# A change to a kernel

A Trainium2 kernel in raw Bass. Each change is traced through the code before it is run; then its result is given, and at the end why.

## The inputs

The reference program's inputs, by name, type and shape:

~~~text
x: float32 [1, 2048, 256]
ctx_2048: float32 [1, 1601, 512]
mask_S_fk1: float32 [2048]
mask_S_fk0: float32 [2048]
L0_xattn_Wq: float32 [256, 1024]
L0_xattn_Wk: float32 [512, 1024]
L0_xattn_Wv: float32 [512, 1024]
L0_xattn_Wo: float32 [1024, 256]
L0_xattn_bo: float32 [256]
L0_xattn_token_indices_A: int32 [2]
L0_xattn_token_indices_B: int32 [2]
L1_xattn_wq: float32 [256, 256]
L1_xattn_wk: float32 [512, 64]
L1_xattn_wv: float32 [512, 64]
L1_xattn_wo: float32 [256, 256]
L1_xattn_norm_w: float32 [256]
L2_xattn_Wq: float32 [256, 1024]
L2_xattn_Wk: float32 [512, 1024]
L2_xattn_Wv: float32 [512, 1024]
L2_xattn_Wo: float32 [1024, 256]
L2_xattn_bo: float32 [256]
L2_xattn_token_indices_A: int32 [2]
L2_xattn_token_indices_B: int32 [2]
L3_xattn_Wq: float32 [256, 1024]
L3_xattn_Wk: float32 [512, 1024]
L3_xattn_Wv: float32 [512, 1024]
L3_xattn_Wo: float32 [1024, 256]
L3_xattn_bo: float32 [256]
L3_xattn_token_indices_A: int32 [2]
L3_xattn_token_indices_B: int32 [2]
~~~

## The kernel

This version passes the check below. Parts that the changes do not touch are left out, as marked.

~~~python
from contextlib import ExitStack
import numpy as np
import concourse.bass as bass
from concourse import mybir
from concourse.alu_op_type import AluOpType as ALU
F32 = mybir.dt.float32
F32R = mybir.dt.float32r
I32 = mybir.dt.int32
ACT = mybir.ActivationFunctionType
AX = mybir.AxisListType
P128 = 128
BIG, HEADS, D = 3, 16, 64
GROUPS, D1 = 4, 16
ROUNDS = HEADS // GROUPS
NQ, NK, C, CC = 2048, 1601, 256, 512
PAIRS = HEADS // 2
QT, KT = NQ // P128, -(-NK // P128)
KREST = NK - (KT - 1) * P128
KP = NK + 1
KCH = [(0, 402), (402, 400), (802, 400), (1202, 400)]
JQ = NQ // 512
CT, CCT = C // P128, CC // P128
SUNITS = QT * len(KCH)
SUPPRESS, SCALE, EPS = 20.0, 0.125, 1e-5
NROWS = 5
NONE = 4096
SCALE1 = D1 ** -0.5
QD = 32
MROW = 3 * QD + D1
NP = 7
HU = KT * JQ
QITEMS = PAIRS * JQ
SROWS = D + 4
MXROW = SROWS
NSTG = 11
S_FROM, S_TO = 7, 23
ROW_ITEM = S_TO + 1
QUADS = BIG * PAIRS // 4
NW = BIG * PAIRS + 2
def rows_of(t):
    return KREST if t == KT - 1 else P128
def words(ap):
    return ap.bitcast(F32)
def part(n, j, parts=4):
    return range(n * j // parts, n * (j + 1) // parts)
PV = [range(t, min(t + 2, KT)) for t in range(0, KT, 2)]
STEPS = len(PV)
ROW_STEP = STEPS - 2
BEFORE_ROW = sum(len(PV[g + 1]) for g in range(ROW_STEP)) * JQ
def units(h, g):
    ahead = 0 if g + 1 < STEPS else 1
    return [(ahead, t, j) for t in PV[(g + 1) % STEPS] for j in range(JQ)] if h + ahead < HEADS else []
def s_tiles(h, g, u):
    if g >= ROW_STEP:
        v = u + (JQ * len(PV[ROW_STEP + 1]) if g > ROW_STEP else 0)
        return 2, (part(SUNITS, v, HU) if h + 2 < HEADS else range(0))
    v = JQ * sum(len(PV[i + 1]) for i in range(g)) + u
    if h + 1 >= HEADS:
        return 1, range(0)
    return 1, (part(SUNITS, v, BEFORE_ROW) if h == 0 else part(SUNITS, HU - BEFORE_ROW + v, HU))
def q_tiles(q):
    return part(SUNITS, q - S_FROM, S_TO - S_FROM) if S_FROM <= q < S_TO else range(0)
def o_item(h, g, u):
    if h % 2 == 1 and h >= 3 and g < 2 and u % 2 == 0:
        return 4 * g + u // 2
    return None
def takes_row(h, g, u):
    return g == ROW_STEP and u == 0 and h + 1 < HEADS
def takes_sums(h, g):
    return g == 1 and h > 0
def dve_tiles(h):
    return [1, 2] if h + 1 < HEADS else [1, 2] + list(range(5, KT - 2))
def pool_tiles(h):
    return list(range(3, KT if h + 1 < HEADS else 5))
def z_banks(H):
    return H + H // HEADS
def adds_before(tiles, H):
    return sum(2 * len(tiles(i % HEADS)) for i in range(H))
def group_o_item(h, g, u):
    return 4 * g + u // 2 if h % GROUPS == 1 and h > GROUPS and g < 2 and u % 2 == 0 else None
def group_q_item(h, g, u):
    return 2 * g + u // 4 if h % GROUPS == 2 and h + GROUPS < HEADS + 2 and g < 2 and u % 4 == 1 else None
# ... lines 83 to 104 left out
RING = ring_order()
RING_AT = {k: i for i, k in enumerate(RING)}
DVE_AT = {}
# ... lines 108 to 110 left out
def before_order():
    out = [("x", i, 0) for i in range(QT // 2)] + [("c", t, 0) for t in range(KT)]
    out += [("k", m, c) for m in range(2) for c in range(4)] + [("g", i, 0) for i in range(4)]
    for qd in range(QUADS):
        out += [("v", qd, t) for t in range(KT)]
        out += [("k", 2 + 4 * qd + i, c) for i in range(4) for c in range(4)]
    return out
# ... lines 118 to 133 left out
GRING = group_order()
GRING_AT = {k: i for i, k in enumerate(GRING)}
GDVE_AT = {}
# ... lines 137 to 139 left out
BEFORE = before_order()
BEFORE_AT = {k: i for i, k in enumerate(BEFORE)}
def attention_layers(nc, a):
    with ExitStack() as ctx:
        base = 16512
        def at(name, shape, offset, dt=F32):
            return nc.alloc_sbuf_tensor_at(name, shape, dt, offset=offset)
        def sem(name):
            return ctx.enter_context(nc.semaphore(name))
        def dram(name, shape):
            return nc.dram_tensor(name, shape, F32, kind="Internal").ap()
# ... lines 151 to 170 left out
        QS = [at(f"QS{b}", [128, NQ], o + 8192 * b, F32R) for b in range(3)]
        o += 3 * 8192
        QX = [at(f"QX{b}", [128, NQ], o + 8192 * b, F32R) for b in range(2)]
        o += 2 * 8192
        KS = [at(f"KS{b}", [128, KP], o + 6432 * b, F32R) for b in range(3)]
# ... lines 176 to 178 left out
        KX = [at(f"KX{b}", [128, KP], o + 6432 * b, F32R) for b in range(2)]
# ... lines 180 to 182 left out
        P = at("P", [128, NP, JQ, 512], o)
# ... lines 184 to 186 left out
        PG = [at(f"PG{i}", [128, 512], o + 2048 * i) for i in range(NP * JQ)]
# ... lines 188 to 198 left out
        On = at("On", [128, NQ], o)
        o += 8192
        Oraw = at("Oraw", [128, 2, 512], o)
        Zs = at("Zs", [128, 512], o + 4096)
        R4 = at("R4", [128, 512], o + 6144)
        Z2 = at("Z2", [128, 2, 512], o + 4096)
        R = at("R", [128, 2, 512], o + 8192)
# ... lines 206 to 240 left out
        KG = [KS[1], KX[0], KS[0], KX[1]]
        GQ = [QX[0], QX[1], QS[2]]
# ... lines 243 to 250 left out
        def bank(name):
            return ctx.enter_context(nc.psum_tensor(name, [128, 512], F32))
        ST = [bank(f"ST{i}") for i in range(3)]
        SS = [bank(f"SS{i}") for i in range(3)]
        OA, OB = bank("OA"), bank("OB")
        OAB = [OA, OB]
        PB = ST + SS + [OA, OB]
        GS = SS + [OB]
        GB = [ST[0], ST[1], OA, OB]
# ... lines 260 to 289 left out
        pe_out, dve_out, d_out = sem("pe_out"), sem("dve_out"), sem("d_out")
        gd_k, gd_wq, gd_wo = sem("gd_k"), sem("gd_wq"), sem("gd_wo")
        act_sq, pe_sq, dve_var = sem("act_sq"), sem("pe_sq"), sem("dve_var")
        dve_inv, act_rms, g_xq = sem("dve_inv"), sem("act_rms"), sem("g_xq")
        pool_ones, dve_sel = sem("pool_ones"), sem("dve_sel")
        gpe_q, gact_q, gpe_o = sem("gpe_q"), sem("gact_q"), sem("gpe_o")
        gd_q, gd_m = [sem(f"gd_q{b}") for b in range(3)], sem("gd_m")
        gpe_s, gdve_ss = sem("gpe_s"), sem("gdve_ss")
        gdve_m, gpe_m = sem("gdve_m"), sem("gpe_m")
        gpe_st, gact_p, gpe_pv = sem("gpe_st"), sem("gact_p"), sem("gpe_pv")
        gact_o, gpe_z = sem("gact_o"), sem("gpe_z")
        gact_z, gdve_r = sem("gact_z"), sem("gdve_r")
        gpool_on = sem("gpool_on")
        def wait(eng, s, value):
            if value > 0:
                eng.wait_ge(s, value)
        def wait_bank(eng, at):
            if at < len(PB):
                return
            kind, n, c = BEFORE[at - len(PB)]
            if kind == "x":
                eng.wait_ge(act_set, n + 1)
            elif kind == "c":
                eng.wait_ge(dve_cl, n + 1 if n < KT - 1 else KT + 1)
            elif kind == "g":
# ... lines 315 to 321 left out
        def wait_ring(eng, at):
            if at < len(SS):
                return
            kind, n, i = RING[at - len(SS)]
            if kind == "z":
                eng.wait_ge(act_z, z_banks(n) + i + 1)
            else:
                eng.wait_ge(dve_ss, DVE_AT[kind, n, i])
        def wait_group_ring(eng, at):
            if at < len(GS):
                return
            kind, n, i = GRING[at - len(GS)]
            if kind == "z":
                eng.wait_ge(gact_z, n + 1)
            else:
                eng.wait_ge(gdve_ss, GDVE_AT[kind, n, i])
        def wait_group_q(eng, rnd):
            for h in range(GROUPS * rnd, GROUPS * rnd + GROUPS):
                eng.wait_ge(gd_q[h % 3], 64 * (h // 3 + 1))
        def wait_added(eng, H, t):
            if t == 0:
                t = 1
            wait(eng, dve_a, added_by(dve_tiles, H, t))
            wait(eng, pool_a, added_by(pool_tiles, H, t))
        def added_by(tiles, H, t):
            mine = tiles(H % HEADS)
            return adds_before(tiles, H) + 2 * (mine.index(t) + 1) if t in mine else 0
        def k_stored(m):
            return 32 + 64 * (m // 2) if m % 2 == 0 else 64 * (m // 2)
        def slot(H, t):
            return (KT * (H % HEADS) + t) % NP
        def s_loaded(H):
            return sum(16 * (7 if i % HEADS == 0 else 4) for i in range(H % 3, H + 1, 3))
        def r_spread(H):
            return 128 * (H + 1 - (H + 1) // HEADS)
        def q_stored(l, q):
            return 16 * (l * len(range(q % NSTG, QITEMS, NSTG)) + q // NSTG + 1)
        block = ctx.enter_context(nc.Block())
        @block.sync
        def _(sp):
# ... lines 362 to 374 left out
            def load_wk(m):
                src = (a["gwk"], a["gwv"])[m] if m < 2 else a["wk"][m - 2, :, :, :]
                sp.dma_start(wk_raw[m % 2][:, :, :], src[:, :, :]).then_inc(d_wk[m % 2], 16)
            def load_wv(u):
                sp.dma_start(wv_raw[u % 2][:, :, :], a["wv"][u, :, :, :]).then_inc(d_wv[u % 2], 16)
            def load_wq(l, r):
                sp.dma_start(words((wqh, wql)[r][:, :, :, :]), dWq[l, r, :, :, :, :]).then_inc(d_wq, 16)
            def load_wq_raw(n):
                sp.dma_start(wq_raw[n % 2][:, :, :], a["wq"][n, :, :, :]).then_inc(d_wqr[n % 2], 16)
# ... lines 384 to 416 left out
            def next_wk(m):
                if m + 4 < NW:
                    sp.wait_ge(dve_wk, m + 3)
                    load_wk(m + 4)
# ... lines 421 to 454 left out
            def load_head_k(H):
                b, n = H % 3, H // 2
                sp.dma_start(words(KS[b][0:D, :]), dK[n, H % 2, 0, :, :]).then_inc(d_s[b], 16)
                sp.dma_start(words(KS[b][D:D + NROWS, :]), dExt[H // HEADS, :, :]).then_inc(d_s[b], 16)
            def load_head_b(H):
                sp.dma_start(words(QS[H % 3][D:SROWS, :]), dBias.rearrange("m r q -> (m r) q")).then_inc(d_s[H % 3], 16)
            def load_head_kx(H):
                sp.dma_start(words(KX[H % 2][:, :]), dK[H // 2, H % 2, :, :, :].rearrange("r d k -> (r d) k"))\
                    .then_inc(d_x[H % 2], 16)
            def wait_q(H):
                for q in range(JQ * (H // 2 % PAIRS), JQ * (H // 2 % PAIRS) + JQ):
                    sp.wait_ge(d_q[q % NSTG], q_stored(H // HEADS, q))
            def load_head_q(H):
                e = H % 2 * D
                sp.dma_start(words(QS[H % 3][0:D, :]), dQ[H // 2, 1, e:e + D, :]).then_inc(d_s[H % 3], 16)
            def load_head_qx(H):
                e = H % 2 * D
                for r in range(2):
                    sp.dma_start(words(QX[H % 2][r * D:r * D + D, :]), dQ[H // 2, r, e:e + D, :]).then_inc(d_x[H % 2], 16)
            def load_v(n):
                sp.dma_start(Vp[n % 2][:, :, :], dV[n, :, :, :]).then_inc(d_v[n % 2], 16)
            def load_wo(n):
                sp.dma_start(wo[n % 2][:, :], a["wo"][n, :, :]).then_inc(d_wo[n % 2], 16)
            def max_row(H):
                sp.wait_ge(dve_ss, DVE_AT["m", H, 0])
                sp.dma_start(words(QS[H % 3][MXROW:MXROW + 1, :]).rearrange("o (t p) -> o t p", p=128),
                             words(mrow[:, :])).then_inc(d_m, 16)
            def spread(H):
                sp.wait_ge(dve_r, z_banks(H) + 1)
                wait(sp, pool_on, 4 * H)
                for j in range(JQ):
                    for half in range(2):
                        r = 64 * (j % 2) + 32 * half
                        sp.dma_start(R[r:r + 32, j // 2, :], R4[32 * j:32 * j + 32, :]).then_inc(d_r, 16)
            def q_phase(l):
# ... lines 490 to 500 left out
                for q in range(QITEMS):
                    n = QITEMS * l + q
                    sp.wait_ge(pool_ql, n + 1)
                    sp.dma_start(dQ[n0 + q // JQ, :, :, q % JQ * 512:q % JQ * 512 + 512].rearrange("r d q -> d r q"),
                                 words(stq[q % NSTG][:, :, :])).then_inc(d_q[q % NSTG], 16)
                    if q == 10 and l == 0:
                        load_head_kx(0)
                    if q == 13:
                        wait_q(H0)
                        load_head_qx(H0)
                    if q == 16 and l == 0:
                        load_head_k(1)
                        load_head_b(1)
                    if q == 18:
                        load_head_q(H0 + 1)
                    if q == 22 and l == 0:
                        load_v(0)
                    if q == ROW_ITEM:
# ... lines 519 to 534 left out
            def head(l, h):
# ... lines 536 to 552 left out
                if h + 2 < HEADS:
                    wait_q(H + 2)
                    load_head_qx(H + 2)
                if h % 2 == 1 and H + 4 < end:
                    sp.wait_ge(pe_pv, KT * (H + 1))
                    load_v(H // 2 + 2)
                if h % 2 == 1 and h >= 3 and H + 2 < end:
                    sp.wait_ge(pe_o, 8 * (H // 2))
                    load_wo(H // 2 + 1)
            def stack(to, hi, lo, order, done):
                for i, r in enumerate(order):
                    rows = QD if i < 3 else D1
                    src = (hi, lo)[r]
                    sp.dma_start(words(to[i * QD:i * QD + rows, :]), src[0:rows, :]).then_inc(done, 16)
            def group_q(h):
                g = h % GROUPS
                if g == 0:
                    sp.wait_ge(gdve_ss, GDVE_AT["q", h // GROUPS, JQ - 1])
                q = slice(g * QD, g * QD + QD)
                stack(GQ[h % 3], words(Q4hi[q, :]), words(Q4lo[q, :]), (0, 1, 0, 1), gd_q[h % 3])
            def group_max(h):
                sp.wait_ge(gdve_ss, GDVE_AT["m", h, 0])
                sp.dma_start(words(GQ[h % 3][MROW:MROW + 1, :]).rearrange("o (t p) -> o t p", p=128),
                             words(mrow[:, :])).then_inc(gd_m, 16)
            def group_layer():
                sp.wait_ge(pe_st, HU * HEADS)
                sp.dma_start(gwq[:, :, :], a["gwq"][0, :, :, :]).then_inc(gd_wq, 16)
                sp.dma_start(gwo[:, :], a["gwo"][0, :, :]).then_inc(gd_wo, 16)
                sp.wait_ge(pool_ones, GROUPS)
                for g in range(GROUPS):
                    k = slice(g * QD, g * QD + QD)
                    stack(KG[g], dKG[0, k, :], dKG[1, k, :], (0, 0, 1, 1), gd_k)
                for h in range(3):
                    group_q(h)
                group_max(0)
                for h in range(HEADS):
                    if h + 1 < HEADS:
                        group_max(h + 1)
                    if h % GROUPS == 0 and h + GROUPS < HEADS:
                        sp.wait_ge(gpe_q, h + GROUPS)
                        sp.dma_start(gwq[:, :, :], a["gwq"][h // GROUPS + 1, :, :, :]).then_inc(gd_wq, 16)
                    if h % GROUPS == 1 and h > GROUPS:
                        sp.wait_ge(gpe_o, 8 * (h // GROUPS))
                        sp.dma_start(gwo[:, :], a["gwo"][h // GROUPS, :, :]).then_inc(gd_wo, 16)
                    if h == HEADS - 3:
                        sp.wait_ge(gpe_q, 4 * ROUNDS)
                        for r in range(2):
                            load_wq(1, r)
                        for n in range(PAIRS, PAIRS + 2):
                            load_v(n)
                            load_wo(n)
                    sp.wait_ge(gpe_st, (h + 1) * HU)
                    if h + 3 < HEADS:
                        group_q(h + 3)
                    if h == HEADS - 4:
                        load_head_k(HEADS)
                    if h == HEADS - 3:
                        load_head_kx(HEADS)
                    if h == HEADS - 2:
                        load_head_k(HEADS + 2)
                for b in range(3):
                    sp.wait_ge(gd_q[b], 64 * len(range(b, HEADS, 3)))
                for H in range(HEADS, HEADS + 3):
                    load_head_b(H)
                load_head_kx(HEADS + 1)
                sp.wait_ge(gpe_o, 8 * ROUNDS)
                load_head_k(HEADS + 1)
            for l in range(BIG):
                q_phase(l)
                for h in range(HEADS):
                    head(l, h)
                if l == 0:
                    group_layer()
            for t in range(0, QT, 4):
                sp.wait_ge(dve_out, t + 4)
                sp.dma_start(a["out"][t * 128:(t + 4) * 128, :].rearrange("(t p) c -> p t c", p=128),
                             x_out[:, t:t + 4, :]).then_inc(d_out, 16)
            sp.wait_ge(d_out, 16 * QT // 4)
        @block.gpsimd
        def _(gp):
# ... lines 633 to 642 left out
            gp.wait_ge(act_g, 4)
            gp.memset(Vg[:, :, :].rearrange("p t (g d) -> p (t g) d", g=GROUPS)[:, :, D1:QD], 1.0).then_inc(pool_vg, 1)
            def divide(H, j):
                c, r, e = j // 2, slice(64 * (j % 2), 64 * (j % 2) + 64), H % 2
                if H % HEADS == HEADS - 1:
                    gp.wait_ge(dve_r, z_banks(H) + c + 1)
                else:
                    gp.wait_ge(d_r, r_spread(H))
                gp.wait_ge(act_o, 2 * H + c + 1)
                wait(gp, pe_o, 8 * (H // 2))
                wait(gp, pool_on, 4 * H + j)
                gp.tensor_tensor(On[64 * e:64 * e + 64, j * 512:(j + 1) * 512], Oraw[r, c, :], R[r, c, :], ALU.mult)\
                    .then_inc(pool_on, 1)
            def head(H):
                first = adds_before(pool_tiles, H)
                for t in range(3, KT):
                    k = rows_of(t)
                    if H % HEADS > 0 and t in (7, 8, 9, 10):
                        gp.wait_ge(pool_a, first + 2 * min(t - 3, len(pool_tiles(H % HEADS))))
                        divide(H - 1, t - 7)
                        gp.wait_ge(pool_on, 4 * H - 3 + t - 7)
                    if t not in pool_tiles(H % HEADS):
                        continue
                    for c in range(2):
                        q = slice(2 * c, 2 * c + 2)
                        out = acc[H % 2][0:k, q, :]
                        gp.wait_ge(act_p, HU * H + JQ * t + 2 * c + 2)
                        if t == 3:
                            gp.wait_ge(dve_a, added_by(dve_tiles, H, 2) - 1 + c)
                        else:
                            gp.wait_ge(pool_a, first + 2 * (t - 4) + c + 1)
                        gp.tensor_tensor(out, out, P[0:k, slot(H, t), q, :], ALU.add).then_inc(pool_a, 1)
            def group_divide(h):
                g = h % GROUPS
                gp.wait_ge(gdve_r, h + 1)
                if g == 0 and h > 0:
                    gp.wait_ge(gpe_o, 8 * (h // GROUPS))
                for j in range(JQ):
                    q = slice(j * QD, j * QD + QD)
                    gp.tensor_tensor(On[g * QD:g * QD + QD, j * 512:(j + 1) * 512], Oraw[q, h % 2, :], R[q, h % 2, :],
                                     ALU.mult).then_inc(gpool_on, 1)
            def group_layer():
                gp.wait_ge(pe_st, HU * HEADS)
                gp.wait_ge(pool_on, 4 * HEADS)
                for k in KG:
                    gp.memset(words(k[3 * QD:4 * QD, :]), 1.0).then_inc(pool_ones, 1)
                for h in range(HEADS):
                    group_divide(h)
            for l in range(BIG):
                for n in range(QITEMS * l, QITEMS * (l + 1)):
                    i = n % QITEMS % NSTG
                    gp.wait_ge(act_qw, n + 1)
# ... lines 695 to 703 left out
        def _(pe):
# ... lines 705 to 723 left out
            def project_k(m):
                pe.wait_ge(dve_wk, m + 1)
                for c, (o, w) in enumerate(KCH):
                    at, b, k = BEFORE_AT["k", m, c], m % 2, slice(o, o + w)
                    wait_bank(pe, at)
                    bank = PB[at % 8][:, 0:w]
                    for ct in range(CCT):
                        pe.matmul(bank, wkh[b][:, ct, :], ch[:, ct, k], start=ct == 0, stop=False)
                        pe.matmul(bank, wkh[b][:, ct, :], cl[:, ct, k], start=False, stop=False)
                        last = pe.matmul(bank, wkl[b][:, ct, :], ch[:, ct, k], start=False, stop=ct == CCT - 1)
                    last.then_inc(pe_k, 1)
# ... lines 735 to 757 left out
            def s_tile(H, i):
                at = RING_AT["s", H, i]
                if i == 0:
                    pe.wait_ge(d_s[H % 3], s_loaded(H))
                wait_ring(pe, at)
                qt, (o, w) = i // len(KCH), KCH[i % len(KCH)]
                pe.matmul(SS[at % 3][:, 0:w], QS[H % 3][0:SROWS, qt * 128:(qt + 1) * 128], KS[H % 3][0:SROWS, o:o + w],
                          start=True, stop=True).then_inc(pe_s, 1)
            def transpose_max(H):
                at = RING_AT["m", H, 0]
                pe.wait_ge(dve_m, H + 1)
                wait_ring(pe, at)
                pe.transpose(SS[at % 3][0:QT, 0:128], negm[:, :], ident[:, :]).then_inc(pe_m, 1)
            def scores(H, t, j):
                n, k = HU * H + JQ * t + j, rows_of(t)
                if t == 0 and j == 0:
                    pe.wait_ge(d_x[H % 2], 48 * (H // 2 + 1))
                    pe.wait_ge(d_m, 16 * (H + 1))
                u = n % (HU * HEADS)
                if u < 3:
                    pe.wait_ge(act_qw, QITEMS * (H // HEADS) + max(i for i in range(QITEMS) if i % 3 == n % 3) + 1)
                wait(pe, act_p, n - 2)
                bank, q = ST[n % 3][0:k, :], slice(j * 512, (j + 1) * 512)
                pe.matmul(bank, KX[H % 2][:, t * 128:t * 128 + k], QX[H % 2][:, q], start=True, stop=False)
                pe.matmul(bank, KS[H % 3][0:MXROW + 1, t * 128:t * 128 + k], QS[H % 3][0:MXROW + 1, q],
                          start=False, stop=True).then_inc(pe_st, 1)
            def values(H, t):
                k, e, n = rows_of(t), H % 2, H // 2
                if t == 0:
                    pe.wait_ge(d_v[n % 2], 16 * (n // 2 + 1))
                    wait(pe, act_o, 2 * H)
                for j in range(JQ):
                    r = 64 * (j % 2)
                    last = pe.matmul(OAB[j // 2][r:r + 64, :], Vp[n % 2][0:k, t, 64 * e:64 * e + 64],
                                     P[0:k, slot(H, t), j, :], start=t == 0, stop=t == KT - 1)
                last.then_inc(pe_pv, 1)
            def sums(H):
                at = RING_AT["z", H, 0]
                wait_added(pe, H, KT - 1)
                wait_ring(pe, at)
                for j in range(JQ):
                    last = pe.matmul(SS[at % 3][32 * j:32 * j + 32, :], ones[:, 0:32], acc[H % 2][:, j, :],
                                     start=True, stop=True)
                last.then_inc(pe_z, 1)
# ... lines 802 to 815 left out
            def output(n, i):
                at, ct, j = RING_AT["o", n, i], i % CT, i // CT
                if i == 0:
                    pe.wait_ge(d_wo[n % 2], 16 * (n // 2 + 1))
                if ct == 0:
                    pe.wait_ge(pool_on, 4 * (2 * n + 1) + j + 1)
                wait_ring(pe, at)
                pe.matmul(SS[at % 3][:, :], wo[n % 2][:, ct * 128:(ct + 1) * 128], On[:, j * 512:(j + 1) * 512],
                          start=True, stop=True).then_inc(pe_o, 1)
            def q_phase(l):
                H0 = l * HEADS
                wait(pe, act_p, HU * H0)
                pe.wait_ge(d_wq, 32 * (l + 1))
                for q in range(QITEMS):
# ... lines 830 to 832 left out
                    if q >= 3:
                        pe.wait_ge(act_qw, n - 2)
                    if l == 0 and q < 4:
                        for b in (q,) if q < 3 else range(3, 8):
                            wait_bank(pe, 8 + max(i for i in range(len(BEFORE)) if i % 8 == b))
# ... lines 838 to 852 left out
            def head(l, h):
                H = l * HEADS + h
                for g in range(STEPS):
# ... lines 856 to 865 left out
                    for t in PV[g]:
                        values(H, t)
                    if h + 1 == HEADS and g + 1 == STEPS:
                        last_sums(H)
                    if takes_sums(h, g):
                        sums(H - 1)
            def end(l):
                for i in range(8):
                    output(l * PAIRS + PAIRS - 1, i)
            def group_project(rnd, j):
                at = GRING_AT["q", rnd, j]
                pe.wait_ge(gd_wq, 16 * (rnd + 1))
                if rnd == 0:
                    pe.wait_ge(g_xq, j + 1)
                wait_group_ring(pe, at)
                for ct in range(CT):
                    last = pe.matmul(GS[at % 4][:, :], gwq[:, ct, :], xq[:, ct, j * 512:(j + 1) * 512],
                                     start=ct == 0, stop=ct == CT - 1)
                last.then_inc(gpe_q, 1)
            def group_s(h, i):
                at = GRING_AT["s", h, i]
                if i == 0:
                    pe.wait_ge(gd_q[h % 3], 64 * (h // 3 + 1))
                wait_group_ring(pe, at)
                qt, (o, w) = i // len(KCH), KCH[i % len(KCH)]
                pe.matmul(GS[at % 4][:, 0:w], GQ[h % 3][0:MROW, qt * 128:(qt + 1) * 128],
                          KG[h % GROUPS][0:MROW, o:o + w], start=True, stop=True).then_inc(gpe_s, 1)
            def group_transpose_max(h):
                at = GRING_AT["m", h, 0]
                pe.wait_ge(gdve_m, h + 1)
                wait_group_ring(pe, at)
                pe.transpose(GS[at % 4][0:QT, 0:128], negm[:, :], ident[:, :]).then_inc(gpe_m, 1)
            def group_scores(h, t, j):
                n, k = HU * h + JQ * t + j, rows_of(t)
                if t == 0 and j == 0:
                    pe.wait_ge(gd_m, 16 * (h + 1))
                wait(pe, gact_p, n - 2)
                pe.matmul(ST[n % 3][0:k, :], KG[h % GROUPS][0:MROW + 1, t * 128:t * 128 + k],
                          GQ[h % 3][0:MROW + 1, j * 512:(j + 1) * 512], start=True, stop=True).then_inc(gpe_st, 1)
            def group_values(h, t):
                k, g = rows_of(t), h % GROUPS
                if t == 0:
                    wait(pe, gact_o, h)
                for j in range(JQ):
                    last = pe.matmul(OA[j * QD:j * QD + QD, :], Vg[0:k, t, g * QD:g * QD + QD],
                                     PG[slot(h, t) * JQ + j][0:k, :], start=t == 0, stop=t == KT - 1)
                last.then_inc(gpe_pv, 1)
            def group_sums(h):
                at = GRING_AT["z", h, 0]
                pe.wait_ge(gact_o, h + 1)
                wait_group_ring(pe, at)
                pe.matmul(GS[at % 4][:, :], sel[:, :], Oraw[:, h % 2, :], start=True, stop=True).then_inc(gpe_z, 1)
            def group_output(rnd, i):
                at, ct, j = GRING_AT["o", rnd, i], i % CT, i // CT
                if i == 0:
                    pe.wait_ge(gd_wo, 16 * (rnd + 1))
                if ct == 0:
                    pe.wait_ge(gpool_on, 4 * GROUPS * rnd + 4 * (GROUPS - 1) + j + 1)
                wait_group_ring(pe, at)
                pe.matmul(GS[at % 4][:, :], gwo[:, ct * 128:(ct + 1) * 128], On[:, j * 512:(j + 1) * 512],
                          start=True, stop=True).then_inc(gpe_o, 1)
            def group_head(h):
# ... lines 928 to 944 left out
            def group_layer():
                pe.wait_ge(act_p, HU * HEADS)
                pe.wait_ge(act_o, 2 * HEADS)
                for j in range(JQ):
                    pe.wait_ge(act_sq, j + 1)
                    for ct in range(CT):
                        last = pe.matmul(GB[j][:, :], ones[:, :], PG[2 * j + ct][:, :], start=ct == 0, stop=ct == CT - 1)
                    last.then_inc(pe_sq, 1)
                pe.wait_ge(dve_ss, DVE_AT["o", PAIRS - 1, 7])
                pe.wait_ge(dve_var, JQ)
                for j in range(JQ):
                    group_project(0, j)
                pe.wait_ge(gd_k, 16 * 4 * GROUPS)
                for i in range(SUNITS):
                    group_s(0, i)
                group_transpose_max(0)
                for t in PV[0]:
                    for j in range(JQ):
                        group_scores(0, t, j)
                pe.wait_ge(pool_vg, 1)
                pe.wait_ge(dve_sel, 4)
                for h in range(HEADS):
                    group_head(h)
                group_sums(HEADS - 1)
                for i in range(8):
                    group_output(ROUNDS - 1, i)
# ... lines 971 to 986 left out
        def _(act):
            def copy(out, in_):
                return act.activation(out, in_, ACT.Copy)
            def wait_stored(l, slots):
                for i in slots:
                    act.wait_ge(d_q[i], q_stored(l, max(range(i, QITEMS, NSTG))))
            def split_x(l, j):
                if l == 0 and j == 0:
                    act.wait_ge(d_ext, 32 * BIG)
                q = slice(j * 512, j * 512 + 512)
                copy(xh[:, :, q], xacc[:, :, q]).then_inc(act_xh, 1)
# ... lines 998 to 1006 left out
            def split_wk(m):
                act.wait_ge(d_wk[m % 2], 16 * (m // 2 + 1))
                wait(act, pe_k, 4 * (m - 1))
                copy(wkh[m % 2][:, :, :], wk_raw[m % 2][:, :, :]).then_inc(act_wk, 1)
            def split_wv(u):
                act.wait_ge(d_wv[u % 2], 16 * (u // 2 + 1))
                wait(act, pe_v, KT * (u // 4))
                copy(wvh[:, :, u % 4, :], wv_raw[u % 2][:, :, :]).then_inc(act_wv, 1)
            def split_wq(n):
                act.wait_ge(d_wqr[n % 2], 16 * (n // 2 + 1))
                wait(act, d_wqo[n % 2], 32 * (n // 2))
                copy(wqs_h[n % 2][:, :, :], wq_raw[n % 2][:, :, :]).then_inc(act_wq, 1)
            def take_k(m):
                for c, (o, w) in enumerate(KCH):
                    act.wait_ge(pe_k, 4 * m + c + 1)
                    bank = PB[BEFORE_AT["k", m, c] % 8]
                    if m == 1:
                        copy(vt[:, o:o + w], bank[:, 0:w]).then_inc(act_k, 1)
                    else:
                        if c == 0 and m >= 2:
                            wait(act, d_k[m % 2], k_stored(m - 2))
                        copy(skh[m % 2][:, o:o + w], bank[:, 0:w]).then_inc(act_k, 1)
            for m in range(2):
# ... lines 1030 to 1043 left out
            for qd in range(QUADS):
                wait(act, d_sv, 64 * qd)
                for t in range(KT):
                    k = rows_of(t)
# ... lines 1048 to 1073 left out
            def take_o(H):
                act.wait_ge(pe_pv, KT * (H + 1))
                for c in range(2):
                    if H % HEADS > 0:
                        act.wait_ge(pool_on, 4 * H - 2 + 2 * c)
                    copy(Oraw[:, c, :], OAB[c][:, :]).then_inc(act_o, 1)
            def take_z(H):
                act.wait_ge(pe_z, z_banks(H) + 1)
                wait(act, dve_r, z_banks(H))
                copy(Zs[:, :], SS[RING_AT["z", H, 0] % 3][:, :]).then_inc(act_z, 1)
            def take_last_z(H):
                act.wait_ge(dve_r, z_banks(H))
                act.wait_ge(d_r, r_spread(H - 1))
                for c in range(2):
                    act.wait_ge(pe_z, z_banks(H) + c + 1)
                    copy(Z2[:, c, :], SS[RING_AT["z", H, c] % 3][:, :]).then_inc(act_z, 1)
            def q_phase(l):
                H0 = l * HEADS
# ... lines 1092 to 1113 left out
            def head(l, h):
                H = l * HEADS + h
# ... lines 1116 to 1121 left out
                if h == 0:
                    wait_stored(l, range(5))
                if h + 1 == HEADS:
                    take_last_z(H)
                take_o(H)
            def group_hi(rnd, j):
                act.wait_ge(gpe_q, 4 * rnd + j + 1)
                if rnd > 0 and j == 0:
                    wait_group_q(act, rnd - 1)
                copy(Q4hi[:, j * 512:(j + 1) * 512], GS[GRING_AT["q", rnd, j] % 4][:, :]).then_inc(gact_q, 1)
            def group_take_z(h):
                act.wait_ge(gpe_z, h + 1)
                wait(act, gdve_r, h - 1)
                copy(Z2[:, h % 2, :], GS[GRING_AT["z", h, 0] % 4][:, :]).then_inc(gact_z, 1)
            def group_take_o(h):
                act.wait_ge(gpe_pv, KT * (h + 1))
                wait(act, gpe_z, h - 1)
                wait(act, gpool_on, 4 * (h - 1))
                copy(Oraw[:, h % 2, :], OA[:, :]).then_inc(gact_o, 1)
            def group_exps(h, t, j):
                n, k, at = HU * h + JQ * t + j, rows_of(t), KT * h + t
                if j == 0 and at >= NP:
                    act.wait_ge(gpe_pv, (at - NP) + 1)
                act.wait_ge(gpe_st, n + 1)
                act.activation(PG[slot(h, t) * JQ + j][0:k, :], ST[n % 3][0:k, :], ACT.Exp, scale=SCALE1).then_inc(gact_p, 1)
            def group_head(h):
                for g in range(STEPS):
                    if takes_sums(h, g - 1):
                        group_take_z(h - 1)
                    for u, (on, t, j) in enumerate(units(h, g)):
                        group_exps(h + on, t, j)
                        if group_q_item(h, g, u) is not None:
                            group_hi(h // GROUPS + 1, group_q_item(h, g, u))
                group_take_o(h)
            def group_layer():
                act.wait_ge(pe_pv, KT * HEADS)
                act.wait_ge(pe_z, z_banks(HEADS))
                for j in range(JQ):
                    act.wait_ge(dve_ss, DVE_AT["o", PAIRS - 1, 2 * j + 1])
                    for ct in range(CT):
                        last = act.activation(PG[2 * j + ct][:, :], xacc[:, ct, j * 512:(j + 1) * 512], ACT.Square)
                    last.then_inc(act_sq, 1)
                for j in range(JQ):
                    q = slice(j * 512, (j + 1) * 512)
                    act.wait_ge(dve_inv, j + 1)
                    act.activation(On[:, q], On[:, q], ACT.Sqrt).then_inc(act_rms, 1)
                for j in range(JQ):
                    group_hi(0, j)
                for t in PV[0]:
                    for j in range(JQ):
                        group_exps(0, t, j)
                for h in range(HEADS):
                    group_head(h)
                group_take_z(HEADS - 1)
# ... lines 1176 to 1182 left out
        def _(dve):
# ... lines 1184 to 1198 left out
            def split_wk(m):
                dve.wait_ge(act_wk, m + 1)
                dve.tensor_tensor(wkl[m % 2][:, :, :], wk_raw[m % 2][:, :, :], wkh[m % 2][:, :, :], ALU.subtract)\
                    .then_inc(dve_wk, 1)
            def split_wv(u):
                dve.wait_ge(act_wv, u + 1)
                dve.tensor_tensor(wvl[:, :, u % 4, :], wv_raw[u % 2][:, :, :], wvh[:, :, u % 4, :], ALU.subtract)\
                    .then_inc(dve_wv, 1)
            def split_wq(n):
                dve.wait_ge(act_wq, n + 1)
                dve.tensor_tensor(wqs_l[n % 2][:, :, :], wq_raw[n % 2][:, :, :], wqs_h[n % 2][:, :, :], ALU.subtract)\
                    .then_inc(dve_wq, 1)
            def take_k(m):
                for c, (o, w) in enumerate(KCH):
                    dve.wait_ge(act_k, 4 * m + c + 1)
                    bank = PB[BEFORE_AT["k", m, c] % 8]
                    dve.tensor_tensor(skl[m % 2][:, o:o + w], bank[:, 0:w], skh[m % 2][:, o:o + w], ALU.subtract)\
                        .then_inc(dve_k, 1)
            def key_rows(l):
# ... lines 1218 to 1242 left out
                dve.wait_ge(dve_tok, n + 6)
                wait(dve, d_ext, 32 * l)
                dve.tensor_scalar(ext[:, :], hit2[:, :], first_row[:, 0:1], None, ALU.add).then_inc(dve_ext, 1)
            for m in range(2):
# ... lines 1247 to 1253 left out
            def split_x(l, j):
                q = slice(j * 512, j * 512 + 512)
                dve.wait_ge(act_xh, JQ * l + j + 1)
                dve.tensor_tensor(xl[:, :, q], xacc[:, :, q], xh[:, :, q], ALU.subtract).then_inc(dve_xl, 1)
# ... lines 1258 to 1270 left out
            def s_max(H, i):
                dve.wait_ge(pe_s, SUNITS * H + i + 1)
                w, c = KCH[i % len(KCH)][1], i % len(KCH)
                dve.tensor_reduce(mpart[H % 2][:, i // len(KCH), c:c + 1], SS[RING_AT["s", H, i] % 3][:, 0:w],
                                  AX.X, ALU.max).then_inc(dve_ss, 1)
            def head_max(H):
                dve.wait_ge(dve_ss, DVE_AT["s", H, SUNITS - 1])
                wait(dve, pe_m, H)
                dve.tensor_reduce(negm[:, :], mpart[H % 2][:, :, :], AX.X, ALU.max, negate=True).then_inc(dve_m, 1)
            def max_row(H):
                dve.wait_ge(pe_m, H + 1)
                wait(dve, d_m, 16 * H)
                dve.tensor_copy(mrow[:, :], SS[RING_AT["m", H, 0] % 3][0:QT, 0:128]).then_inc(dve_ss, 1)
            def add(H, t):
                k = rows_of(t)
                for c in range(2):
# ... lines 1287 to 1289 left out
                    if t == 1:
                        wait(dve, pe_z, z_banks(H - 1))
                        dve.tensor_tensor(out, P[:, slot(H, 0), q, :], P[:, slot(H, 1), q, :], ALU.add).then_inc(dve_a, 1)
                    else:
# ... lines 1294 to 1298 left out
            def reciprocals(H):
                dve.wait_ge(act_z, z_banks(H) + 1)
                wait(dve, d_r, r_spread(H - 1))
                dve.reciprocal(R4[:, :], Zs[:, :]).then_inc(dve_r, 1)
            def last_reciprocals(H, c):
                dve.wait_ge(act_z, z_banks(H) + c + 1)
                dve.wait_ge(pool_on, 4 * H)
                dve.reciprocal(R[:, c, :], Z2[:, c, :]).then_inc(dve_r, 1)
            def add_output(n, i):
                dve.wait_ge(pe_o, 8 * n + i + 1)
                x, bank = xacc[:, i % CT, i // CT * 512:i // CT * 512 + 512], SS[RING_AT["o", n, i] % 3]
                if n % PAIRS == 0:
                    dve.wait_ge(d_small, 16 * (BIG + 1))
                    dve.scalar_tensor_tensor(x, bank[:, :], bo[:, n // PAIRS, i % CT:i % CT + 1], x, ALU.add, ALU.add)\
                        .then_inc(dve_ss, 1)
                else:
                    dve.tensor_tensor(x, bank[:, :], x, ALU.add).then_inc(dve_ss, 1)
            def q_phase(l):
                H0 = l * HEADS
                if l > 0:
                    split_x(l, JQ - 1)
                for q in range(QITEMS):
                    for i in q_tiles(q):
                        s_max(H0, i)
                    if q == ROW_ITEM:
                        head_max(H0)
                        max_row(H0)
            def head(l, h):
                H = l * HEADS + h
                for g in range(STEPS):
                    for u in range(len(units(h, g))):
# ... lines 1330 to 1334 left out
                        for i in tiles:
                            s_max(H + ahead, i)
                    if g == ROW_STEP - 1 and h + 1 < HEADS:
                        head_max(H + 1)
                    if h + 1 < HEADS:
                        for t in dve_tiles(h)[g:g + 1]:
                            add(H, t)
                    else:
                        for t in PV[g]:
                            if t in dve_tiles(h):
                                add(H, t)
                    if h > 0 and g == 2:
                        reciprocals(H - 1)
            def end(l):
                H, n = l * HEADS + HEADS - 1, l * PAIRS + PAIRS - 1
                for c in range(2):
                    last_reciprocals(H, c)
                for i in range(8):
                    add_output(n, i)
                    if l == 1 and i % 2 == 1 and i > 1:
                        split_x(l + 1, (i - 3) // 2)
            def group_lo(rnd, j):
                q = slice(j * 512, (j + 1) * 512)
                dve.wait_ge(gact_q, 4 * rnd + j + 1)
                dve.tensor_tensor(Q4lo[:, q], GS[GRING_AT["q", rnd, j] % 4][:, :], Q4hi[:, q], ALU.subtract).then_inc(gdve_ss, 1)
            def group_s_max(h, i):
                w, c = KCH[i % len(KCH)][1], i % len(KCH)
                dve.wait_ge(gpe_s, h * SUNITS + i + 1)
                dve.tensor_reduce(mpart[h % 2][:, i // len(KCH), c:c + 1], GS[GRING_AT["s", h, i] % 4][:, 0:w],
                                  AX.X, ALU.max).then_inc(gdve_ss, 1)
            def group_head_max(h):
                dve.wait_ge(gdve_ss, GDVE_AT["s", h, SUNITS - 1])
                wait(dve, gpe_m, h)
                dve.tensor_reduce(negm[:, :], mpart[h % 2][:, :, :], AX.X, ALU.max, negate=True).then_inc(gdve_m, 1)
            def group_max_row(h):
                dve.wait_ge(gpe_m, h + 1)
                wait(dve, gd_m, 16 * h)
                dve.tensor_copy(mrow[:, :], GS[GRING_AT["m", h, 0] % 4][0:QT, 0:128]).then_inc(gdve_ss, 1)
            def group_reciprocals(h):
                dve.wait_ge(gact_z, h + 1)
                wait(dve, gpool_on, 4 * (h - 1))
                dve.reciprocal(R[:, h % 2, :], Z2[:, h % 2, :]).then_inc(gdve_r, 1)
            def group_add(rnd, i):
                ct, j = i % CT, i // CT
                dve.wait_ge(gpe_o, 8 * rnd + i + 1)
                x = xacc[:, ct, j * 512:(j + 1) * 512]
                dve.tensor_tensor(x, GS[GRING_AT["o", rnd, i] % 4][:, :], x, ALU.add).then_inc(gdve_ss, 1)
            def group_head(h):
                for g in range(STEPS):
                    for u in range(len(units(h, g))):
                        if takes_row(h, g, u):
                            group_max_row(h + 1)
                        if group_o_item(h, g, u) is not None:
                            group_add(h // GROUPS - 1, group_o_item(h, g, u))
                        if group_q_item(h, g, u) is not None:
                            group_lo(h // GROUPS + 1, group_q_item(h, g, u))
                        ahead, tiles = s_tiles(h, g, u)
                        for i in tiles:
                            group_s_max(h + ahead, i)
                    if g == ROW_STEP - 1 and h + 1 < HEADS:
                        group_head_max(h + 1)
                    if g == 2 and h > 0:
                        group_reciprocals(h - 1)
            def group_layer():
                for j in range(GROUPS):
                    dve.tensor_scalar(sel[:, j * QD:(j + 1) * QD], ones[:, 0:QD], ident[:, j * QD + D1:j * QD + D1 + 1],
                                      None, ALU.mult).then_inc(dve_sel, 1)
                dve.wait_ge(d_small, 64)
                def scaled(j):
                    q = slice(j * 512, (j + 1) * 512)
                    dve.wait_ge(act_rms, j + 1)
                    for ct in range(CT):
                        last = dve.scalar_tensor_tensor(xq[:, ct, q], xacc[:, ct, q], nw[:, ct:ct + 1], On[:, q],
                                                        ALU.mult, ALU.mult)
                    last.then_inc(g_xq, 1)
                for j in range(JQ):
                    q = slice(j * 512, (j + 1) * 512)
                    dve.wait_ge(pe_sq, j + 1)
                    dve.tensor_scalar(rawQ[:, q], GB[j][:, :], 1.0 / C, EPS, ALU.mult, ALU.add).then_inc(dve_var, 1)
                    dve.wait_ge(dve_var, j + 1)
                    dve.reciprocal(On[:, q], rawQ[:, q]).then_inc(dve_inv, 1)
                    if j > 0:
                        scaled(j - 1)
                scaled(JQ - 1)
                for j in range(JQ):
                    group_lo(0, j)
                for i in range(SUNITS):
                    group_s_max(0, i)
                group_head_max(0)
                group_max_row(0)
                for h in range(HEADS):
                    group_head(h)
                group_reciprocals(HEADS - 1)
                for i in range(8):
                    group_add(ROUNDS - 1, i)
                    if i % 2 == 1 and i > 1:
                        split_x(1, (i - 3) // 2)
            for l in range(BIG):
# ... lines 1433 to 1441 left out
def kernel(**inp):
# ... lines 1443 to 1452 left out
    for l, k in enumerate(big):
# ... lines 1454 to 1458 left out
        A, B = np.asarray(inp[k + "token_indices_A"]), np.asarray(inp[k + "token_indices_B"])
# ... lines 1460 to 1462 left out
    def quadrants(w):
        out = np.zeros((w.shape[0], GROUPS, QD), f)
        out[:, :, :D1] = w
        return np.ascontiguousarray(out.reshape(-1, P128, GROUPS * QD).transpose(1, 0, 2))
    gq = np.asarray(inp["L1_xattn_wq"]).reshape(C, GROUPS, ROUNDS, D1)
    gwq = np.stack([quadrants(gq[:, :, r]) for r in range(ROUNDS)] + [quadrants(gq[:, :, 0])])
    gwo = np.zeros((ROUNDS, GROUPS, QD, C), f)
    gwo[:, :, :D1] = np.asarray(inp["L1_xattn_wo"]).reshape(GROUPS, ROUNDS, D1, C).transpose(1, 0, 2, 3)
    def columns(w, n):
        w = w.reshape(BIG, n, P128, PAIRS, 2 * D).transpose(0, 3, 2, 1, 4).reshape(BIG * PAIRS, P128, n, 2 * D)
        return np.ascontiguousarray(np.concatenate([w, w[:1]]))
    def vectors(v):
        return np.ascontiguousarray(v.reshape(BIG, CT, P128).transpose(0, 2, 1))
    wo = wo.reshape(BIG * PAIRS, 2 * D, C)
    arrays = {
# ... lines 1478 to 1482 left out
        "bo": vectors(bo), "tok": tok,
        "gwk": quadrants(np.asarray(inp["L1_xattn_wk"]).reshape(CC, GROUPS, D1)),
        "gwv": quadrants(np.asarray(inp["L1_xattn_wv"]).reshape(CC, GROUPS, D1)),
        "gwq": gwq, "gwo": gwo.reshape(ROUNDS, P128, C),
        "nw": np.ascontiguousarray(np.asarray(inp["L1_xattn_norm_w"]).reshape(CT, P128).T),
        "key": np.tile(np.minimum(np.arange(KP), NK - 1).astype(f), (NROWS, 1)),
    }
    nc = bacc.Bacc("TRN2", target_bir_lowering=False, num_devices=1)
    aps = {k: nc.dram_tensor(f"in_{k}", v.shape, mybir.dt.from_np(v.dtype), kind="ExternalInput").ap()
           for k, v in arrays.items()}
    aps["out"] = nc.dram_tensor("out", (NQ, C), F32, kind="ExternalOutput").ap()
# ... lines 1494 to 1497 left out
~~~

## The check

Each version is built for the chip and then run in the instruction-level simulator with its race detector on. The run must end, and the outputs must be finite and agree with the reference within bounds. A version can fail by a data race, a semaphore race, a deadlock, NaN or inf, wrong values, a read of memory that it has not written, or a refusal by the build. The simulator fills memory that was never written with NaN and refuses most reads of bytes that still belong to an earlier tile.

## Change 1, to the kernel above

~~~diff
--- before.py
+++ after.py
@@ -299,6 +299,7 @@
         gpe_st, gact_p, gpe_pv = sem("gpe_st"), sem("gact_p"), sem("gpe_pv")
         gact_o, gpe_z = sem("gact_o"), sem("gpe_z")
         gact_z, gdve_r = sem("gact_z"), sem("gdve_r")
+        gd_z, gd_r = sem("gd_z"), sem("gd_r")
         gpool_on = sem("gpool_on")
         def wait(eng, s, value):
             if value > 0:
@@ -574,6 +575,13 @@
                 sp.wait_ge(gdve_ss, GDVE_AT["m", h, 0])
                 sp.dma_start(words(GQ[h % 3][MROW:MROW + 1, :]).rearrange("o (t p) -> o t p", p=128),
                              words(mrow[:, :])).then_inc(gd_m, 16)
+            def group_denominators(h):
+                rows = Oraw[D1::QD, h % 2, :].rearrange("j (a b) -> j a b", b=D1)
+                sp.wait_ge(gact_o, h + 1)
+                wait(sp, gdve_r, h - 1)
+                sp.dma_start(R[:, h % 2, 0:D1], rows).then_inc(gd_z, 16)
+                sp.wait_ge(gdve_r, h + 1)
+                sp.dma_start(rows, R[:, h % 2, D1:2 * D1]).then_inc(gd_r, 16)
             def group_layer():
                 sp.wait_ge(pe_st, HU * HEADS)
                 sp.dma_start(gwq[:, :, :], a["gwq"][0, :, :, :]).then_inc(gd_wq, 16)
@@ -586,6 +594,8 @@
                     group_q(h)
                 group_max(0)
                 for h in range(HEADS):
+                    if h > 0:
+                        group_denominators(h - 1)
                     if h + 1 < HEADS:
                         group_max(h + 1)
                     if h % GROUPS == 0 and h + GROUPS < HEADS:
@@ -614,6 +624,7 @@
                     sp.wait_ge(gd_q[b], 64 * len(range(b, HEADS, 3)))
                 for H in range(HEADS, HEADS + 3):
                     load_head_b(H)
+                group_denominators(HEADS - 1)
                 load_head_kx(HEADS + 1)
                 sp.wait_ge(gpe_o, 8 * ROUNDS)
                 load_head_k(HEADS + 1)
@@ -674,12 +685,12 @@
                         gp.tensor_tensor(out, out, P[0:k, slot(H, t), q, :], ALU.add).then_inc(pool_a, 1)
             def group_divide(h):
                 g = h % GROUPS
-                gp.wait_ge(gdve_r, h + 1)
+                gp.wait_ge(gact_z, h + 1)
                 if g == 0 and h > 0:
                     gp.wait_ge(gpe_o, 8 * (h // GROUPS))
                 for j in range(JQ):
                     q = slice(j * QD, j * QD + QD)
-                    gp.tensor_tensor(On[g * QD:g * QD + QD, j * 512:(j + 1) * 512], Oraw[q, h % 2, :], R[q, h % 2, :],
+                    gp.tensor_tensor(On[g * QD:g * QD + QD, j * 512:(j + 1) * 512], Oraw[q, h % 2, :], Z2[q, h % 2, :],
                                      ALU.mult).then_inc(gpool_on, 1)
             def group_layer():
                 gp.wait_ge(pe_st, HU * HEADS)
@@ -912,7 +923,7 @@
                 last.then_inc(gpe_pv, 1)
             def group_sums(h):
                 at = GRING_AT["z", h, 0]
-                pe.wait_ge(gact_o, h + 1)
+                pe.wait_ge(gd_r, 16 * (h + 1))
                 wait_group_ring(pe, at)
                 pe.matmul(GS[at % 4][:, :], sel[:, :], Oraw[:, h % 2, :], start=True, stop=True).then_inc(gpe_z, 1)
             def group_output(rnd, i):
@@ -1131,7 +1142,7 @@
                 copy(Q4hi[:, j * 512:(j + 1) * 512], GS[GRING_AT["q", rnd, j] % 4][:, :]).then_inc(gact_q, 1)
             def group_take_z(h):
                 act.wait_ge(gpe_z, h + 1)
-                wait(act, gdve_r, h - 1)
+                wait(act, gpool_on, 4 * (h - 1))
                 copy(Z2[:, h % 2, :], GS[GRING_AT["z", h, 0] % 4][:, :]).then_inc(gact_z, 1)
             def group_take_o(h):
                 act.wait_ge(gpe_pv, KT * (h + 1))
@@ -1371,9 +1382,9 @@
                 wait(dve, gd_m, 16 * h)
                 dve.tensor_copy(mrow[:, :], GS[GRING_AT["m", h, 0] % 4][0:QT, 0:128]).then_inc(gdve_ss, 1)
             def group_reciprocals(h):
-                dve.wait_ge(gact_z, h + 1)
-                wait(dve, gpool_on, 4 * (h - 1))
-                dve.reciprocal(R[:, h % 2, :], Z2[:, h % 2, :]).then_inc(gdve_r, 1)
+                dve.wait_ge(gd_z, 16 * (h + 1))
+                wait(dve, gd_r, 16 * (h - 1))
+                dve.reciprocal(R[:, h % 2, D1:2 * D1], R[:, h % 2, 0:D1]).then_inc(gdve_r, 1)
             def group_add(rnd, i):
                 ct, j = i % CT, i // CT
                 dve.wait_ge(gpe_o, 8 * rnd + i + 1)
@@ -1393,7 +1404,7 @@
                             group_s_max(h + ahead, i)
                     if g == ROW_STEP - 1 and h + 1 < HEADS:
                         group_head_max(h + 1)
-                    if g == 2 and h > 0:
+                    if g == 0 and h > 0:
                         group_reciprocals(h - 1)
             def group_layer():
                 for j in range(GROUPS):
~~~

### Trace

1. The hunks, in order.
 - Semaphores `gd_z` and `gd_r` are added.
 - SP gains `group_denominators(h)`. It copies Oraw partitions 16, 48, 80, 112 into `R[:, h % 2, 0:16]` (`gd_z`), then copies `R[:, h % 2, 16:32]` back to those rows (`gd_r`).
 - SP calls it for h-1 at the top of each group-loop trip with h > 0, and for head 15 after the `load_head_b` loop.
 - Pool's `group_divide` waits on `gact_z` and multiplies by Z2 instead of R.
 - PE's `group_sums` waits on `gd_r` instead of `gact_o`.
 - ACT's `group_take_z` waits on `gpool_on` 4(h-1) instead of `gdve_r` h-1.
 - DVE's `group_reciprocals` waits on `gd_z` and `gd_r`, and works on 16 columns of R.
 - The DVE call moves from g == 2 to g == 0.

2. Shapes and legality. `Oraw[D1::QD, h % 2, :]` starts at partition 16 with step 32: 4 partitions of 512 elements, viewed as [4, 32, 16], which is 2048 elements. `R[:, h % 2, 0:D1]` is [128, 16], also 2048. Only dim 0 crosses partitions; the later dims stay inside one row, which is what the Trainium skill's DMA rules ask for. An existing DMA already pairs views of differing shape ([1, 16, 128] with `mrow`, 16 rows by 128). The reciprocal reads and writes SBUF, both from partition 0. Nothing printed makes a refusal likely.

3. Does the arithmetic still hold? `sel` takes `ident` column 32j+16, so it broadcasts partition 32j+16 over 32 output partitions. With 1/z now in that row, the matmul spreads 1/z, and Z2 times Oraw is the quotient. Row 16 itself becomes 1/z squared, but `gwo` is zero in rows 16 to 31 of each block. The values agree with the old form.

4. First use of R in the group layer. Big-layer Pool `divide` reads R until `pool_on` reaches 64. Pool waits for `pool_on` 4 * HEADS before the `pool_ones` memsets, and SP waits `pool_ones` before its group loop. The first R write is ordered by that chain.

5. Reuse of R, head h against h-2. The `gd_z` DMA overwrites columns 0:16 after `wait(sp, gdve_r, h - 1)`, so reciprocal h-2 has finished reading. The reciprocal overwrites columns 16:32 after `gd_r` 16(h-1), so the copy-back of h-2 has finished reading. Both are covered.

6. Reuse of Oraw and Z2. `group_take_o(h)` waits `gpool_on` 4(h-1), so divide h-2 is finished; that divide followed `gact_z`, hence `gpe_z`, hence `gd_r`. `group_take_z(h)` waits the same Pool count before writing Z2, whose reader is now Pool. The moved waits match the moved readers.

7. Can two `gd_r` DMAs share the semaphore in flight? ACT's printed `group_head(h)` calls `group_take_z(h - 1)` at g = 2 and `group_take_o(h)` at its end. The former needs `gpe_z` h, therefore `gd_r` 16h. SP's `gact_o` h+1 wait for head h follows that, so the copy-back of h-1 has landed in full. For `gd_z`, SP has waited `gdve_r` h in the previous call, and that reciprocal waited `gd_z` 16h. No overlap of increments.

8. Does SP reach each call early enough for DVE? SP is in order and carries other waits. Start-up: SP issues `group_q(0)` to `group_q(2)`, then `group_max(0)`. Trip 0 does `group_max(1)`, waits `gpe_st` HU, and calls `group_q(3)`; 3 % 4 is not 0, so no `gdve_ss` wait arises there.

9. SP trip 1: `group_denominators(0)` waits `gact_o` 1, raises `gd_z` to 16, waits `gdve_r` 1 and raises `gd_r` to 16. DVE reaches `group_reciprocals(0)` at the end of step 0 of head 1. Its earlier S maxima there are for head 2, whose operands come from `group_q(2)`, already issued. This first exchange can complete. SP then goes to `group_max(2)`, waits `gpe_st` 2 * HU, and calls `group_q(4)`.

10. `group_q(4)` has g = 0, so it executes `sp.wait_ge(gdve_ss, GDVE_AT["q", h // GROUPS, JQ - 1])`, which is `("q", 1, 3)`. Who produces it? `group_lo(1, 3)`, called where `group_q_item(h, g, u)` equals 3. The function requires h % 4 == 2, g < 2 and u % 4 == 1, and returns 2g + u // 4. Rnd 1 means h = 2. The items are: g=0,u=1 gives 0; g=0,u=5 gives 1; g=1,u=1 gives 2; g=1,u=5 gives 3. So the awaited increment lies in DVE head 2, step 1, unit 5.

11. DVE head 2, step 0: the units run, then `if g == 0 and h > 0: group_reciprocals(h - 1)` calls `group_reciprocals(1)`, whose first wait is `gd_z` >= 32. Step 1 lies behind it in DVE program order.

12. Who raises `gd_z` from 16 to 32? Only `group_denominators(1)`, at the top of SP trip 2. SP is still in trip 1, inside `group_q(4)`, waiting for the DVE step 1 item. So SP waits on DVE head 2 step 1, and DVE waits in head 2 step 0 for SP trip 2. Could `gdve_ss` reach the target by another route? It is incremented only by DVE, in DVE order, and `GDVE_AT` is the count at that item. Its construction is left out, but ACT reads the same index as the point where `Q4lo` is complete: `wait_group_q` and the stack DMAs of `Q4lo` rely on it. A smaller target would let the DMA read `Q4lo` before `group_lo(1, 3)` wrote it.

13. Did the old placement avoid this? Before, the reciprocal waited on `gact_z`, raised by ACT after PE, with no SP step in the chain, and it stood at g == 2. The cycle needs both the new SP dependency and a call ahead of step 1; the diff supplies both.

14. Remaining places. The call for head 15 stands after the `gd_q` waits, which only await DMAs already issued; no such cycle shows there. `load_head_kx(HEADS + 1)` behind it is merely delayed. PE's omitted `group_head` does not matter to the cycle, since neither blocking wait passes through it.

15. Weighing. Buffer reuse, semaphore sharing and arithmetic close. The SP/DVE cycle at `group_q(4)` against `group_reciprocals(1)` is certain on every schedule, as both queues are in order. A refusal of the strided DMA view would come earlier, but nothing printed supports one. The forecast is a hang in the group layer, around head 2.

Verdict before the run: it deadlocks (chance of passing: 3 in 100).

### Result

The version deadlocked.

~~~text
DeadlockException: Deadlock detected!
simulate(): machine quiescent with 42 timeline(s) still parked — deadlock:
  core 0 I-1168: parked on SemWait { wait: SyncWait { sync_type: semaphore, id: 207, ant_name: Some("gdve_ss"), wait_mode: sem_ge_imm, wait_value: Some(233), wait_reg: None }, receive_overhead_ns: 0 }
  core 0 I-16274: parked on SemWait { wait: SyncWait { sync_type: semaphore, id: 207, ant_name: Some("gdve_ss"), wait_mode: sem_ge_imm, wait_value: Some(226), wait_reg: None }, receive_overhead_ns: 29 }
  core 0 I-35957: parked on SemWait { wait: SyncWait { sync_type: semaphore, id: 210, ant_name: Some("gpe_st"), wait_mode: sem_ge_imm, wait_value: Some(124), wait_reg: None }, receive_overhead_ns: 8 }
  core 0 I-3850: parked on SemWait { wait: SyncWait { sync_type: semaphore, id: 215, ant_name: Some("gact_z"), wait_mode: sem_ge_imm, wait_value: Some(2), wait_reg: None }, receive_overhead_ns: 35 }
[cut]
~~~

## Trying a fix

Steps 10 to 12 found it: SP waits in `group_q(4)` for `gdve_ss` 233, while 225 increments precede DVE's early `group_reciprocals(1)`. PE's 226 likely follows. The `g == 0` call is at fault; with `group_q(4)` left ahead of `group_denominators(1)` on SP, it must follow `group_lo(1, 3)` at step 1, unit 5.

~~~diff
--- before.py
+++ after.py
@@ -1405,5 +1405,5 @@
                     if g == ROW_STEP - 1 and h + 1 < HEADS:
                         group_head_max(h + 1)
-                    if g == 0 and h > 0:
+                    if g == 1 and h > 0:
                         group_reciprocals(h - 1)
             def group_layer():
~~~

At the end of step 1 DVE has already run `group_lo(1, 3)`, so SP leaves `group_q(4)`, enters trip 2 and raises `gd_z` to 32; heads 8 and 12 repeat the pattern. The main risk is PE's left-out `group_head`: `group_sums` must come after the S tiles of step 1. ACT waiting for `gpe_st` 124 in step 1 shows it does not stand after step 0. Reuse of R and Z2 by the next layer appears ordered through PE. Chance of passing: 88 in 100.

The patched version passed the check.

The run confirms that a call after the `q` items of step 1 breaks the cycle, and it bears out the guess about the left-out `group_head`; a chip did not run this version. The patch cures the fault by program order alone and adds no wait. It gives up one of the two steps by which the change had moved the reciprocals forward. The printed code shows no second place to mend.

## Why change 1 failed

The rule comes from in-order queues: a wait must not stand ahead of an instruction of the same queue that its producer needs. Before the change, `gact_z` guarded the reciprocals, and no DMA behind `group_q` stood between it and DVE. A chip would hang too: the waits themselves cannot be satisfied, which the Trainium skill's page on debugging hangs lists as a usual cause.

The trace in hindsight. The forecast of the trace was right, and steps 10 to 12 decided it. One statement in step 12 is false: the printed ACT code does not read the `GDVE_AT` index. `wait_group_q` waits on the `gd_q` semaphores, and in the printed code it is SP's `group_q` that waits on `GDVE_AT["q", ...]` before it stacks `Q4hi` and `Q4lo`. The cycle does not depend on that statement. Step 12 also rested on the left-out construction of `GDVE_AT`; the parked value 233 equals the recounted position of q item 3 in round 1 and settles that doubt. The simulated deadlock also settles step 2: the build accepted the strided DMA views, and they pass in the patched version. The reuse and arithmetic closures of steps 3 to 7 agree with that pass, which settles nothing about the chip.

To carry over. When a change makes another engine depend on new DMAs in the SP queue, list every wait already in that queue before each new DMA, and check that its producer does not stand behind the new dependency, either in its own program order or through the waits of other queues.
